# A change to a kernel

A Trainium2 kernel in raw Bass. Each change is traced through the code before it is run; then its result is given, and at the end why.

## The inputs

The reference program's inputs, by name, type and shape:

~~~text
dense_ctx: float32 [2048, 16]
ids: int32 [2048, 39]
tbl_0: float32 [1000, 16]
tbl_1: float32 [125000, 16]
tbl_2: float32 [1250, 16]
tbl_3: float32 [12500, 16]
tbl_4: float32 [125000, 16]
tbl_5: float32 [1000, 16]
tbl_6: float32 [1000, 16]
tbl_7: float32 [125000, 16]
tbl_8: float32 [1250, 16]
tbl_9: float32 [1250, 16]
tbl_10: float32 [125000, 16]
tbl_11: float32 [125000, 16]
tbl_12: float32 [1000, 16]
tbl_13: float32 [12500, 16]
tbl_14: float32 [1250, 16]
tbl_15: float32 [12500, 16]
tbl_16: float32 [1000, 16]
tbl_17: float32 [1000, 16]
tbl_18: float32 [125000, 16]
tbl_19: float32 [1000, 16]
tbl_20: float32 [125000, 16]
tbl_21: float32 [1250, 16]
tbl_22: float32 [12500, 16]
tbl_23: float32 [1250, 16]
tbl_24: float32 [125000, 16]
tbl_25: float32 [1000, 16]
tbl_26: float32 [12500, 16]
tbl_27: float32 [12500, 16]
tbl_28: float32 [1000, 16]
tbl_29: float32 [12500, 16]
tbl_30: float32 [12500, 16]
tbl_31: float32 [1000, 16]
tbl_32: float32 [125000, 16]
tbl_33: float32 [125000, 16]
tbl_34: float32 [1000, 16]
tbl_35: float32 [12500, 16]
tbl_36: float32 [12500, 16]
tbl_37: float32 [12500, 16]
tbl_38: float32 [1000, 16]
W_top1: float32 [272, 512]
b_top1: float32 [512]
W_top2: float32 [512, 256]
b_top2: float32 [256]
W_top3: float32 [256, 1]
L0_rec_w0: float32 [39, 39, 128]
L0_rec_w1: float32 [39, 64, 128]
L0_rec_w2: float32 [39, 64, 128]
L0_rec_b0: float32 [128]
L0_rec_b1: float32 [128]
L0_rec_b2: float32 [128]
~~~

## The kernel

This version passes the check below.

~~~python
import numpy as np
import concourse.bass as bass
from concourse import mybir
from concourse.alu_op_type import AluOpType as ALU
from contextlib import ExitStack
BATCH, FIELDS, DIM = 2048, 39, 16
MAPS = 128
HALF = MAPS // 2
ROWS = 128
GROUPS = BATCH // ROWS
CHAN = DIM // 2
COLS = ROWS * CHAN
BANK = 512
CHUNKS = 2 * GROUPS
SHIFTS = FIELDS // 2 + 1
PER0 = 3
N0 = -(-SHIFTS // PER0)
N1 = -(-FIELDS // 2)
TILES = N1 + N0 + N1
LO = 64
SPLIT = LO + FIELDS
TRIPLE = FIELDS * PER0
PERIODIC = N1 * MAPS
BACK = PERIODIC + TRIPLE + PER0 * (N0 - 1)
PICK_W = BACK + TRIPLE
D1, D2, D3, DENSE = 272, 512, 256, 16
PAIRED = range(0, N1)
SQUARED = range(N1, N1 + N0)
LAST = range(N1 + N0, TILES)
PLAN = "FFFFFFFFFFFFFFFFFFFFFFFFFFFFFFFFFFFFFFFFFFFFFFF"
LAG = 3
SUB = 2
NF, NR, NS = 6, 0, 0
OFFSET = 9
def layer_of(j):
    return 1 if j in PAIRED else 0 if j in SQUARED else 2
def rows_of(j):
    if j in SQUARED:
        u = j - N1
        return FIELDS * min(PER0, SHIFTS - PER0 * u)
    t = j if j in PAIRED else j - N1 - N0
    return HALF * min(2, FIELDS - 2 * t)
def rank(j, kinds):
    return sum(PLAN[i] in kinds for i in range(j))
def earlier(j, kinds, ring):
    mine = rank(j, kinds) % ring
    for i in reversed(range(j)):
        if PLAN[i] in kinds and rank(i, kinds) % ring == mine:
            return 0, i
    for i in reversed(range(TILES)):
        if PLAN[i] in kinds and rank(i, kinds) % ring == mine:
            return 1, i
class Turn:
    def __init__(self, loop, plus):
        self.loop, self.plus = loop, plus
        self.fixed, self.odd = loop is None, plus % 2
    def shift(self, n):
        return Turn(self.loop, self.plus + n)
    def number(self):
        return self.plus
    def real(self):
        return not self.fixed or 0 <= self.plus < CHUNKS
    def count(self, per, plus):
        return self.linear(2 * per, per * self.plus + plus)
    def group(self, per, plus):
        return self.linear(per, per * (self.plus // 2) + plus)
    def linear(self, per, plus):
        return plus if self.fixed else self.loop * per + plus
def turns(engine, emit, loops=GROUPS - 1):
    for j in range(TILES):
        emit(Turn(None, -1), j)
    for p in range(2 * TILES + OFFSET):
        emit(Turn(None, p // TILES), p % TILES)
    with engine.Fori(1, loops) as g:
        for p in range(OFFSET, OFFSET + 2 * TILES):
            emit(Turn(g, p // TILES), p % TILES)
    for p in range(2 * loops * TILES + OFFSET, CHUNKS * TILES + OFFSET):
        emit(Turn(None, p // TILES), p % TILES)
def build(nc, a, out):
    f32, f32r, i32 = mybir.dt.float32, mybir.dt.float32r, mybir.dt.int32
    ACT, AX = mybir.ActivationFunctionType, mybir.AxisListType
    SPLITS = "VG"
    plan_f, plan_r = PLAN.count("F"), TILES - PLAN.count("F")
    first_r = sum(PLAN[j] in SPLITS for j in SQUARED)
    ctx = ExitStack()
    with ctx:
        def sb(name, shape, dt=f32):
            return ctx.enter_context(nc.sbuf_tensor(name, shape, dt))
        def ps(name, banks):
            return ctx.enter_context(nc.psum_tensor(name, [128, banks * BANK], f32))
        def sem(name):
            return ctx.enter_context(nc.semaphore(name))
        spread = sb("spread", [128, N1, COLS])
        w_plain = sb("w_plain", [128, max(plan_f, 1), MAPS])
        w_high = sb("w_high", [128, max(plan_r, 1), MAPS], f32r)
        w_low = sb("w_low", [128, max(plan_r, 1), MAPS], f32r)
        pick = sb("pick", [SPLIT, PICK_W], f32r)
        ident = sb("ident", [128, 128])
        bias = sb("bias", [128, 3])
        mark = sb("mark", [128, 2])
        rows_id = sb("rows_id", [ROWS, FIELDS], i32)
        landed = sb("landed", [ROWS, FIELDS, DIM])
        rows_x = sb("rows_x", [ROWS, FIELDS, DIM])
        x_split = sb("x_split", [SPLIT, COLS], f32r)
        x_thrice = sb("x_thrice", [TRIPLE, COLS])
        maps1 = sb("maps1", [128, COLS])
        direct01 = sb("direct01", [128, COLS])
        direct2 = sb("direct2", [128, COLS])
        sums = sb("sums", [128, 2, 2, ROWS])
        feats = sb("feats", [128, 2, BATCH])
        prod_f = sb("prod_f", [128, NF, COLS])
        if plan_r:
            prod_r = sb("prod_r", [128, NR, COLS])
            high = sb("high", [128, NS, COLS], f32r)
            low = sb("low", [128, NS, COLS], f32r)
        zacc = [ps("zacc_a", 2), ps("zacc_b", 2)]
        maps2 = ps("maps2", 2)
        side = [ps("side_a", 1), ps("side_b", 1)]
        s_const = sem("s_const")
        s_wload = sem("s_wload")
        s_zero = sem("s_zero")
        s_prep = sem("s_prep")
        s_fold = sem("s_fold")
        s_ids = sem("s_ids")
        s_mark = sem("s_mark")
        s_gather = sem("s_gather")
        s_rows = sem("s_rows")
        s_side = sem("s_side")
        s_high = sem("s_high")
        s_low = sem("s_low")
        s_thrice = sem("s_thrice")
        s_spread = sem("s_spread")
        s_prod = sem("s_prod")
        s_square = sem("s_square")
        s_round = sem("s_round")
        s_lowv = sem("s_lowv")
        s_lowg = sem("s_lowg")
        s_mm = sem("s_mm")
        s_z0 = sem("s_z0")
        s_z1 = sem("s_z1")
        s_z2 = sem("s_z2")
        s_sum01 = sem("s_sum01")
        s_sum2 = sem("s_sum2")
        s_feat = sem("s_feat")
        s_mlp = sem("s_mlp")
        s_dense = sem("s_dense")
        s_dense_c = sem("s_dense_c")
        s_h = sem("s_h")
        s_hc = sem("s_hc")
        s_out = sem("s_out")
        def n_kind(turn, j, kinds):
            at_start = sum(PLAN[i] in kinds for i in SQUARED)
            if turn.fixed and turn.number() < 0:
                return rank(j, kinds) - rank(N1, kinds)
            if turn.fixed and turn.number() == CHUNKS - 1 and j in LAST:
                return turn.count(rank(TILES, kinds), rank(j, kinds))
            return turn.count(rank(TILES, kinds), at_start + rank(j, kinds))
        def n_tile(turn, j):
            return n_kind(turn, j, "FVG")
        def n_prod(turn, j):
            return turn.count(2 * N1, j if j in PAIRED else j - N0)
        def n_square(turn, j):
            return turn.shift(1).count(2 * N0, 2 * (j - N1))
        def n_side(turn, use):
            return turn.count(SIDES, use)
        TURN_X, THRICE, SQUARE_X, SPREAD_X = 0, 2, 4, 4 + 2 * N0
        SIDES = SPREAD_X + 2 * N1
        def has(turn, j):
            if j in SQUARED:
                return turn.shift(1).real()
            return turn.real()
        def before(turn, j, kinds, ring):
            back, i = earlier(j, kinds, ring)
            then = turn.shift(-back) if back else turn
            if then.fixed and not has(then, i):
                return before(then, i, kinds, ring) if then.number() >= 0 or i in LAST else None
            return then, i
        def slot(j, kinds, ring):
            return rank(j, kinds) % ring
        staged = spread[:, :, :].rearrange("p t c -> p (t c)")
        st0a = staged[:, 0:N0 * MAPS].rearrange("p (t s) -> p t s", s=MAPS)
        st0b = staged[:, N0 * MAPS:2 * N0 * MAPS].rearrange("p (t s) -> p t s", s=MAPS)
        st1 = staged[:, 2 * N0 * MAPS:(2 * N0 + N1) * MAPS].rearrange("p (t s) -> p t s", s=MAPS)
        st2 = staged[:, (2 * N0 + N1) * MAPS:(2 * N0 + 2 * N1) * MAPS].rearrange("p (t s) -> p t s", s=MAPS)
        st_pick = staged[0:SPLIT, 8192:8192 + PICK_W]
        at = [0]
        def mlp(parts, n):
            at[0] += n
            return staged[0:parts, at[0] - n:at[0]]
        m_w1 = mlp(128, 2 * D2).rearrange("p (t n) -> p t n", t=2)
        m_w1d = mlp(DENSE, D2)
        m_w2 = mlp(128, 4 * D3).rearrange("p (t n) -> p t n", t=4)
        m_w3 = mlp(128, 2)
        m_b1 = mlp(128, 4)
        m_b2 = mlp(128, 2)
        m_dense = mlp(128, GROUPS * DENSE).rearrange("p (g e) -> p g e", e=DENSE)
        m_ctx = mlp(DENSE, BATCH)
        m_h1 = mlp(128, 2 * 4 * BANK).rearrange("p (b t n) -> p b t n", b=2, t=4)
        m_h2 = mlp(128, 2 * 2 * BANK).rearrange("p (b t n) -> p b t n", b=2, t=2)
        m_y = mlp(1, BATCH)
        def mlp_bank(n, m):
            k = 7 * n + m
            return zacc[k % 4 // 2][:, k % 2 * BANK:(k % 2 + 1) * BANK]
        w0, w1, w2 = a["L0_rec_w0"], a["L0_rec_w1"], a["L0_rec_w2"]
        FULL = N1 - 1
        block = ctx.enter_context(nc.Block())
        @block.sync
        def _(sp):
            n_w = 0
            sp.dma_start(st_pick, a["pick"]).then_inc(s_const, 16)
            sp.dma_start(ident[:, :], a["ident"]).then_inc(s_const, 16)
            for n, b in enumerate(("L0_rec_b0", "L0_rec_b1", "L0_rec_b2")):
                sp.dma_start(bias[:, n:n + 1], a[b].rearrange("(p o) -> p o", o=1)).then_inc(s_const, 16)
            for w, st in ((w1, st1), (w2, st2)):
                flat = w.rearrange("h k s -> (h k) s")
                sp.dma_start(st[:, 0:FULL, :], flat[0:FULL * 128, :].rearrange("(t p) s -> p t s", p=128)
                             ).then_inc(s_wload, 16)
                sp.dma_start(st[0:HALF, FULL, :], flat[FULL * 128:, :]).then_inc(s_wload, 16)
            flat = w0.rearrange("h k s -> (h k) s")
            sp.wait_ge(s_zero, 1)
            for u, s, lo, hi in W0_RUNS:
                f, g = (lo - s) % FIELDS, (lo + PER0 * u) % FIELDS
                for st, start in ((st0a, f * FIELDS + g), (st0b, g * FIELDS + f)):
                    if st is st0b and u == s == 0:
                        continue
                    stop = start + (hi - lo - 1) * (FIELDS + 1) + 1
                    sp.dma_start(st[s * FIELDS + lo:s * FIELDS + hi, u, :], flat[start:stop:FIELDS + 1, :]
                                 ).then_inc(s_wload, 16)
            ids = a["ids"]
            sp.dma_start(rows_id[:, :], ids[0:ROWS, :]).then_inc(s_ids, 16)
            with sp.Fori(1, GROUPS) as g:
                sp.wait_ge(s_gather, g * (16 * FIELDS))
                sp.dma_start(rows_id[:, :], ids[bass.ds(g * ROWS, ROWS), :]).then_inc(s_ids, 16)
            sp.wait_ge(s_prod, 2 * N1 * CHUNKS)
            wt1, wt2 = a["W_top1"], a["W_top2"]
            loads = [
                (m_w1[0:HALF, 0, :], wt1[HALF:2 * HALF, :]), (m_w1[HALF:128, 0, :], wt1[0:HALF, :]),
                (m_w1[:, 1, :], wt1[MAPS:2 * MAPS, :]), (m_w1d, wt1[2 * MAPS:D1, :]),
                (m_w2, wt2.rearrange("(t p) n -> p t n", p=128)),
                (m_w3, a["W_top3"].rearrange("(t p) o -> p (t o)", p=128)),
                (m_b1, a["b_top1"].rearrange("(t p) -> p t", p=128)),
                (m_b2, a["b_top2"].rearrange("(t p) -> p t", p=128)),
                (m_dense, a["dense_ctx"].rearrange("(g p) e -> p g e", p=128)),
            ]
            assert len(loads) == MLP_LOADS
            for dst, src in loads:
                sp.dma_start(dst, src, allow_slow_non_contiguous=True).then_inc(s_mlp, 16)
            sp.wait_ge(s_hc, 28)
            sp.dma_start(out.rearrange("b o -> o b"), m_y[0:1, :]).then_inc(s_out, 16)
            sp.wait_ge(s_out, 16)
        @block.gpsimd
        def _(pool):
            tables = [a[f"tbl_{f}"] for f in range(FIELDS)]
            nc.gpsimd.memset(mark[:, :], 0.0).then_inc(s_mark, 1)
            def gather(f):
                nc.gpsimd.indirect_dma_start(
                    out=landed[:, f, :], out_offset=None, in_=tables[f],
                    in_offset=bass.IndirectOffsetOnAxis(ap=rows_id[:, f:f + 1], axis=0),
                ).then_inc(s_gather, 16)
            def emit(turn, j):
                if turn.fixed and turn.number() == -1 and j == 0:
                    pool.wait_ge(s_ids, 16)
                    for f in range(FIELDS):
                        gather(f)
                nxt = turn.shift(3 if turn.odd else 2)
                half = FIELDS // 2 + 1
                f = j if turn.odd else half + j
                if nxt.real() and f < (half if turn.odd else FIELDS):
                    if turn.odd and j == 0:
                        pool.wait_ge(s_ids, nxt.group(16, 16))
                        pool.wait_ge(s_rows, nxt.group(1, 0))
                        pool.wait_ge(s_mark, nxt.group(1, 0))
                        nc.gpsimd.tensor_tensor(mark[:, 0:1], mark[:, 0:1], mark[:, 1:2], ALU.add
                                                ).then_inc(s_mark, 1)
                    gather(f)
                if PLAN[j] == "G" and has(turn, j):
                    s = slot(j, SPLITS, NS)
                    p = slot(j, SPLITS, NR)
                    rows = rows_of(j)
                    pool.wait_ge(s_round, n_kind(turn, j, SPLITS) + 1)
                    was = before(turn, j, SPLITS, NS)
                    if was:
                        pool.wait_ge(s_mm, n_tile(*was) + 1)
                    nc.gpsimd.tensor_tensor(low[0:rows, s, :], prod_r[0:rows, p, :], high[0:rows, s, :],
                                            ALU.subtract).then_inc(s_lowg, 1)
            turns(pool, emit, GROUPS - 2)
        @block.scalar
        def _(act):
            def take(turn, layer):
                z = zacc[(turn.odd + {1: 0, 0: 1, 2: 0}[layer]) % 2]
                b = bias[:, layer:layer + 1]
                if layer == 2:
                    act.wait_ge(s_mm, n_tile(turn, TILES - 1) + 1)
                    if not turn.fixed or turn.number() > 0:
                        act.wait_ge(s_sum2, turn.count(1, 0))
                    nc.scalar.activation(direct2[:, :], z[:, :], ACT.Relu, bias=b).then_inc(s_z2, 1)
                    return
                if layer == 0:
                    act.wait_ge(s_mm, n_tile(turn, N1 + N0 - 1) + 1)
                    if turn.real():
                        act.wait_ge(s_prod, turn.count(2 * N1, N1))
                        act.wait_ge(s_sum01, turn.count(1, 1))
                    to, keep, s = maps1, HALF, s_z0
                else:
                    act.wait_ge(s_mm, n_tile(turn, N1 - 1) + 1)
                    if not turn.fixed or turn.number() > 0:
                        act.wait_ge(s_prod, turn.count(2 * N1, 0))
                        act.wait_ge(s_sum01, turn.count(1, 0))
                    to, keep, s = maps2, 0, s_z1
                nc.scalar.activation(to[0:HALF, :], z[0:HALF, :], ACT.Relu, bias=b[0:HALF, :])
                nc.scalar.activation(to[HALF:128, :], z[0:HALF, :], ACT.Relu, bias=b[0:HALF, :])
                nc.scalar.activation(direct01[keep:keep + HALF, :], z[HALF:128, :], ACT.Relu,
                                     bias=b[HALF:128, :]).then_inc(s, 1)
            def spread_tile(turn, t):
                nxt = turn.shift(1)
                rows = rows_of(t)
                for hf in range(2):
                    use = SPREAD_X + 2 * t + hf
                    act.wait_ge(s_side, n_side(nxt, use) + 1)
                    if turn.real() and hf == 0:
                        act.wait_ge(s_prod, n_prod(turn, N1 + N0 + t) + 1)
                    nc.scalar.activation(spread[0:rows, t, hf * BANK:(hf + 1) * BANK],
                                         side[use % 2][0:rows, :], ACT.Copy).then_inc(s_spread, 1)
            def emit(turn, j):
                nxt, last = turn.shift(1), turn.shift(-1)
                if turn.fixed and turn.number() == -1 and j == 0:
                    act.wait_ge(s_gather, 16 * FIELDS)
                    nc.scalar.activation(rows_x[:, :, :], landed[:, :, :], ACT.Copy).then_inc(s_rows, 1)
                    act.wait_ge(s_const, 16 * 5)
                    act.wait_ge(s_prep, 1)
                    act.wait_ge(s_zero, 2)
                if PLAN[j] in SPLITS and has(turn, j):
                    s, p, rows = slot(j, SPLITS, NS), slot(j, SPLITS, NR), rows_of(j)
                    if j in SQUARED:
                        act.wait_ge(s_square, n_square(turn, j) + 2)
                    else:
                        act.wait_ge(s_prod, n_prod(turn, j) + 1)
                    was = before(turn, j, SPLITS, NS)
                    if was:
                        act.wait_ge(s_mm, n_tile(*was) + 1)
                    nc.scalar.activation(high[0:rows, s, :], prod_r[0:rows, p, :], ACT.Copy
                                         ).then_inc(s_round, 1)
                if nxt.real():
                    if j in (1 + LAG, 3 + LAG):
                        hf = (j - 1 - LAG) // 2
                        act.wait_ge(s_side, n_side(nxt, TURN_X + hf) + 1)
                        nc.scalar.activation(x_split[0:FIELDS, hf * BANK:(hf + 1) * BANK],
                                             side[hf][0:FIELDS, :], ACT.Copy).then_inc(s_high, 1)
                    if j in (8 + LAG, 9 + LAG):
                        hf = j - 8 - LAG
                        act.wait_ge(s_side, n_side(nxt, THRICE + hf) + 1)
                        if turn.real():
                            act.wait_ge(s_square, turn.count(2 * N0, 2 * N0))
                        nc.scalar.activation(x_thrice[:, hf * BANK:(hf + 1) * BANK],
                                             side[hf][0:TRIPLE, :], ACT.Copy).then_inc(s_thrice, 1)
                    if j == N1 + N0 - 1 + LAG:
                        take(turn, 0)
                    t = j - N1 - N0 - LAG
                    if 0 <= t:
                        spread_tile(turn, t)
                if j < LAG and turn.real():
                    spread_tile(last, N1 - LAG + j)
                if j == N1 - 1 + LAG and turn.real():
                    take(turn, 1)
                if j == LAG - 1 and last.real():
                    take(last, 2)
                if j == 40 and not turn.odd and turn.shift(2).real():
                    act.wait_ge(s_gather, turn.group(16 * FIELDS, 2 * 16 * FIELDS))
                    act.wait_ge(s_side, n_side(nxt, TURN_X + 1) + 1)
                    nc.scalar.activation(rows_x[:, :, :], landed[:, :, :], ACT.Copy).then_inc(s_rows, 1)
            turns(act, emit)
            act.wait_ge(s_mlp, 16 * MLP_LOADS)
            for n in range(4):
                act.wait_ge(s_dense, n + 1)
                nc.scalar.activation(m_ctx[:, n * BANK:(n + 1) * BANK], side[n % 2][0:DENSE, :], ACT.Copy
                                     ).then_inc(s_dense_c, 1)
            for n in range(4):
                for m in range(7):
                    act.wait_ge(s_h, 7 * n + m + 1)
                    bank = mlp_bank(n, m)
                    if m < 4:
                        nc.scalar.activation(m_h1[:, n % 2, m, :], bank, ACT.Relu, bias=m_b1[:, m:m + 1]
                                             ).then_inc(s_hc, 1)
                    elif m < 6:
                        nc.scalar.activation(m_h2[:, n % 2, m - 4, :], bank, ACT.Relu, bias=m_b2[:, m - 4:m - 3]
                                             ).then_inc(s_hc, 1)
                    else:
                        nc.scalar.activation(m_y[0:1, n * BANK:(n + 1) * BANK], bank[0:1, :], ACT.Copy
                                             ).then_inc(s_hc, 1)
        @block.vector
        def _(dve):
            nc.vector.memset(st0b[:, 0, :], 0.0).then_inc(s_zero, 1)
            nc.vector.memset(x_split[32:64, :].bitcast(f32), 0.0).then_inc(s_zero, 1)
            dve.wait_ge(s_const, 16 * 5)
            nc.vector.tensor_copy(pick[:, :], st_pick)
            dve.wait_ge(s_wload, 16 * N_WLOADS)
            nc.vector.tensor_tensor(st0a[0:TRIPLE, 0:N0 - 1, :], st0a[0:TRIPLE, 0:N0 - 1, :], st0b[0:TRIPLE, 0:N0 - 1, :],
                                    ALU.add)
            tail = rows_of(N1 + N0 - 1)
            nc.vector.tensor_tensor(st0a[0:tail, N0 - 1, :], st0a[0:tail, N0 - 1, :], st0b[0:tail, N0 - 1, :],
                                    ALU.add).then_inc(s_fold, 1)
            dve.wait_ge(s_fold, 1)
            for j in range(TILES):
                rows = rows_of(j)
                src = (st1[0:rows, j, :] if j in PAIRED else st0a[0:rows, j - N1, :] if j in SQUARED
                       else st2[0:rows, j - N1 - N0, :])
                if PLAN[j] == "F":
                    last = nc.vector.tensor_copy(w_plain[0:rows, rank(j, "F"), :], src)
                else:
                    last = nc.vector.tensor_copy(w_high[0:rows, rank(j, SPLITS), :], src)
            last.then_inc(s_fold, 1)
            dve.wait_ge(s_fold, 2)
            for j in range(TILES):
                rows = rows_of(j)
                src = (st1[0:rows, j, :] if j in PAIRED else st0a[0:rows, j - N1, :] if j in SQUARED
                       else st2[0:rows, j - N1 - N0, :])
                if PLAN[j] != "F":
                    r = rank(j, SPLITS)
                    last = nc.vector.tensor_tensor(w_low[0:rows, r, :], src, w_high[0:rows, r, :], ALU.subtract)
            if plan_r:
                last.then_inc(s_fold, 1)
                dve.wait_ge(s_fold, 3)
            nc.vector.memset(sums[:, :, :, :], 0.0).then_inc(s_prep, 1)
            def low_part(turn, j):
                s, p, rows = slot(j, SPLITS, NS), slot(j, SPLITS, NR), rows_of(j)
                dve.wait_ge(s_round, n_kind(turn, j, SPLITS) + 1)
                was = before(turn, j, SPLITS, NS)
                if was:
                    dve.wait_ge(s_mm, n_tile(*was) + 1)
                nc.vector.tensor_tensor(low[0:rows, s, :], prod_r[0:rows, p, :], high[0:rows, s, :],
                                        ALU.subtract).then_inc(s_lowv, 1)
            def product(turn, j):
                rows = rows_of(j)
                if PLAN[j] == "F":
                    to = prod_f[0:rows, slot(j, "F", NF), :]
                    was = before(turn, j, "F", NF)
                    if was:
                        dve.wait_ge(s_mm, n_tile(*was) + 1)
                else:
                    to = prod_r[0:rows, slot(j, SPLITS, NR), :]
                    was = before(turn, j, SPLITS, NR)
                    if was:
                        k = PLAN[was[1]]
                        dve.wait_ge(s_lowv if k == "V" else s_lowg, n_kind(*was, k) + 1)
                if j in SQUARED:
                    u, nxt = j - N1, turn.shift(1)
                    if u == 0:
                        dve.wait_ge(s_thrice, nxt.count(2, 2))
                    for hf in range(2):
                        use = SQUARE_X + 2 * u + hf
                        dve.wait_ge(s_side, n_side(nxt, use) + 1)
                        nc.vector.tensor_tensor(to[:, hf * BANK:(hf + 1) * BANK], side[use % 2][0:rows, :],
                                                x_thrice[0:rows, hf * BANK:(hf + 1) * BANK], ALU.mult
                                                ).then_inc(s_square, 1)
                    return
                t = j if j in PAIRED else j - N1 - N0
                if j in PAIRED:
                    if t == 0:
                        dve.wait_ge(s_z0, turn.count(1, 1))
                    dve.wait_ge(s_spread, turn.count(2 * N1, 2 * t + 2))
                elif t == 0:
                    dve.wait_ge(s_z1, turn.count(1, 1))
                maps = maps1 if j in PAIRED else maps2
                nc.vector.tensor_tensor(to, spread[0:rows, t, :], maps[0:rows, :], ALU.mult).then_inc(s_prod, 1)
            def channel_sum(turn, which):
                src, ready, done = ((direct01, s_z1, s_sum01), (direct2, s_z2, s_sum2))[which]
                dve.wait_ge(ready, turn.count(1, 1))
                if not turn.odd and (not turn.fixed or turn.number() > 0):
                    dve.wait_ge(s_feat, turn.count(1, 0))
                nc.vector.tensor_reduce(sums[:, which, turn.odd, :],
                                        src[:, :].rearrange("p (d b) -> p b d", b=ROWS), AX.X, ALU.add
                                        ).then_inc(done, 1)
            def feature(turn, which):
                dve.wait_ge((s_sum01, s_sum2)[which], turn.count(1, 1))
                nc.vector.tensor_tensor(feats[:, which, bass.ds(turn.group(ROWS, 0), ROWS)],
                                        sums[:, which, 0, :], sums[:, which, 1, :], ALU.add).then_inc(s_feat, 1)
            def emit(turn, j):
                nxt, last = turn.shift(1), turn.shift(-1)
                if has(turn, j):
                    product(turn, j)
                then, i = (turn, j - SUB) if j >= SUB else (last, j - SUB + TILES)
                if PLAN[i] == "V" and has(then, i):
                    low_part(then, i)
                if nxt.real() and j in (7, 8):
                    hf = j - 7
                    dve.wait_ge(s_high, nxt.count(2, hf + 1))
                    nc.vector.tensor_tensor(x_split[LO:SPLIT, hf * BANK:(hf + 1) * BANK], side[hf][0:FIELDS, :],
                                            x_split[0:FIELDS, hf * BANK:(hf + 1) * BANK], ALU.subtract
                                            ).then_inc(s_low, 1)
                if turn.real() and j == N1 + LAG + 2:
                    channel_sum(turn, 0)
                if turn.real() and turn.odd and j == N1 + LAG + 4:
                    feature(turn, 0)
                if last.real() and j == LAG + 2:
                    channel_sum(last, 1)
                if last.real() and last.odd and j == LAG + 4:
                    feature(last, 1)
            turns(dve, emit)
        @block.tensor
        def _(pe):
            def contract(turn, j):
                layer = layer_of(j)
                z = zacc[(turn.odd + {1: 0, 0: 1, 2: 0}[layer]) % 2]
                rows = rows_of(j)
                of = {1: PAIRED, 0: SQUARED, 2: LAST}[layer]
                first, last = j == of[0], j == of[-1]
                if first and layer == 1:
                    pe.wait_ge(s_z0, turn.count(1, 1))
                    if not turn.fixed or turn.number() > 0:
                        pe.wait_ge(s_z1, turn.count(1, 0))
                if first and layer == 0 and turn.real():
                    if not turn.fixed or turn.number() > 0:
                        pe.wait_ge(s_z2, turn.count(1, 0))
                if first and layer == 2:
                    pe.wait_ge(s_z1, turn.count(1, 1))
                def mm(hf, w, x, start, stop):
                    return nc.tensor.matmul(z[:, hf * BANK:(hf + 1) * BANK], w, x[:, hf * BANK:(hf + 1) * BANK],
                                            start=start, stop=stop)
                if PLAN[j] == "F":
                    if j in SQUARED:
                        pe.wait_ge(s_square, n_square(turn, j) + 2)
                    else:
                        pe.wait_ge(s_prod, n_prod(turn, j) + 1)
                    x = prod_f[0:rows, slot(j, "F", NF), :]
                    for hf in range(2):
                        done = mm(hf, w_plain[0:rows, rank(j, "F"), :], x, first, last)
                else:
                    s, r = slot(j, SPLITS, NS), rank(j, SPLITS)
                    wh, wl = w_high[0:rows, r, :], w_low[0:rows, r, :]
                    pe.wait_ge(s_round, n_kind(turn, j, SPLITS) + 1)
                    for hf in range(2):
                        mm(hf, wl, high[0:rows, s, :], first, False)
                    for hf in range(2):
                        mm(hf, wh, high[0:rows, s, :], False, False)
                    k = PLAN[j]
                    pe.wait_ge(s_lowv if k == "V" else s_lowg, n_kind(turn, j, k) + 1)
                    for hf in range(2):
                        done = mm(hf, wh, low[0:rows, s, :], False, last)
                done.then_inc(s_mm, 1)
            def side_work(turn, j):
                nxt = turn.shift(1)
                if not nxt.real():
                    return
                xh = [x_split[:, hf * BANK:(hf + 1) * BANK] for hf in range(2)]
                if j in (1, 3):
                    hf = (j - 1) // 2
                    if hf == 0:
                        pe.wait_ge(s_rows, nxt.group(1, 1))
                    if turn.real():
                        pe.wait_ge(s_spread, turn.count(2 * N1, 2 * N1 - 1 + hf))
                    for d in range(CHAN // 2):
                        done = nc.tensor.matmul(side[hf][0:FIELDS, d * ROWS:(d + 1) * ROWS],
                                                rows_x[:, :, nxt.odd * CHAN + hf * CHAN // 2 + d], ident[:, :],
                                                start=d == 0, stop=d == CHAN // 2 - 1, skip_group_check=True)
                    done.then_inc(s_side, 1)
                if j in (8, 9):
                    hf = j - 8
                    pe.wait_ge(s_low, nxt.count(2, hf + 1))
                    nc.tensor.matmul(side[hf][0:TRIPLE, :],
                                     pick[:, BACK:BACK + TRIPLE], xh[hf],
                                     start=True, stop=True).then_inc(s_side, 1)
                u = j - N1 + 3
                if 0 <= u < N0:
                    sel = pick[:, PERIODIC + PER0 * u:PERIODIC + PER0 * u + TRIPLE]
                    for hf in range(2):
                        if u == 0:
                            pe.wait_ge(s_thrice, nxt.count(2, hf + 1))
                        else:
                            pe.wait_ge(s_square, nxt.count(2 * N0, 2 * u - 1 + hf))
                        nc.tensor.matmul(side[hf][0:TRIPLE, :], sel, xh[hf],
                                         start=True, stop=True).then_inc(s_side, 1)
                t = j - N1 - N0
                if 0 <= t:
                    for hf in range(2):
                        if t == 0:
                            pe.wait_ge(s_square, nxt.count(2 * N0, 2 * N0 - 1 + hf))
                        else:
                            pe.wait_ge(s_spread, nxt.count(2 * N1, 2 * t - 1 + hf))
                        nc.tensor.matmul(side[hf][:, :], pick[:, t * MAPS:(t + 1) * MAPS], xh[hf],
                                         start=True, stop=True).then_inc(s_side, 1)
            def emit(turn, j):
                if turn.fixed and turn.number() == -1 and j == 0:
                    pe.wait_ge(s_const, 16 * 5)
                    pe.wait_ge(s_prep, 1)
                if has(turn, j):
                    contract(turn, j)
                side_work(turn, j)
            turns(pe, emit)
            pe.wait_ge(s_mlp, 16 * MLP_LOADS)
            for n in range(4):
                if n >= 2:
                    pe.wait_ge(s_dense_c, n - 1)
                for g in range(4):
                    done = nc.tensor.matmul(side[n % 2][0:DENSE, g * ROWS:(g + 1) * ROWS], m_dense[:, 4 * n + g, :],
                                            ident[:, :], start=g == 0, stop=g == 3, skip_group_check=True)
                done.then_inc(s_dense, 1)
            pe.wait_ge(s_feat, 2 * GROUPS)
            pe.wait_ge(s_z2, CHUNKS)
            for n in range(4):
                cols = slice(n * BANK, (n + 1) * BANK)
                for m in range(7):
                    k = 7 * n + m
                    if m == 0:
                        pe.wait_ge(s_dense_c, n + 1)
                    if m in (4, 6):
                        pe.wait_ge(s_hc, k)
                    elif k >= 4:
                        pe.wait_ge(s_hc, k - 3)
                    bank = mlp_bank(n, m)
                    if m < 4:
                        ms = slice(m * 128, (m + 1) * 128)
                        nc.tensor.matmul(bank, m_w1[:, 0, ms], feats[:, 0, cols], start=True, stop=False)
                        nc.tensor.matmul(bank, m_w1[:, 1, ms], feats[:, 1, cols], start=False, stop=False)
                        done = nc.tensor.matmul(bank, m_w1d[:, ms], m_ctx[:, cols], start=False, stop=True)
                    elif m < 6:
                        ms = slice((m - 4) * 128, (m - 3) * 128)
                        for q in range(4):
                            done = nc.tensor.matmul(bank, m_w2[:, q, ms], m_h1[:, n % 2, q, :],
                                                    start=q == 0, stop=q == 3)
                    else:
                        for q in range(2):
                            done = nc.tensor.matmul(bank[0:1, :], m_w3[:, q:q + 1], m_h2[:, n % 2, q, :],
                                                    start=q == 0, stop=q == 1)
                    done.then_inc(s_h, 1)
MLP_LOADS = 9
def w0_runs():
    runs = []
    for j in range(SHIFTS):
        u, s = divmod(j, PER0)
        cuts = sorted({0, s, FIELDS - PER0 * u, FIELDS})
        runs += [(u, s, lo, hi) for lo, hi in zip(cuts, cuts[1:])]
    return runs
W0_RUNS = w0_runs()
N_WLOADS = 4 + 2 * len(W0_RUNS) - sum(u == s == 0 for u, s, _, _ in W0_RUNS)
def selections():
    pick = np.zeros((SPLIT, PICK_W), np.float32)
    for at in (0, LO):
        for f in range(FIELDS):
            pick[at + f, f * HALF:(f + 1) * HALF] = 1.0
            pick[at + f, PERIODIC + f:BACK:FIELDS] = 1.0
            for s in range(PER0):
                pick[at + f, BACK + s * FIELDS + (f + s) % FIELDS] = 1.0
    return pick
def kernel(**inputs):
    import concourse.bacc as _bacc
    from concourse.bass_utils import run_bass_kernel_spmd as _run
    nc = _bacc.Bacc("TRN2", target_bir_lowering=False, num_devices=1)
    arrays, args = {}, {}
    given = {name: np.ascontiguousarray(x) for name, x in inputs.items()}
    given["pick"] = selections()
    given["ident"] = np.eye(128, dtype=np.float32)
    for name, x in given.items():
        arrays[f"in_{name}"] = x
        args[name] = nc.dram_tensor(f"in_{name}", x.shape, mybir.dt.from_np(x.dtype), kind="ExternalInput").ap()
    out = nc.dram_tensor("out", (BATCH, 1), mybir.dt.float32, kind="ExternalOutput").ap()
    build(nc, args, out)
    return _run(nc, [arrays], core_ids=[0]).results[0]["out"]
~~~

## The check

Each version is built for the chip and then run in the instruction-level simulator with its race detector on. The run must end, and the outputs must be finite and agree with the reference within bounds. A version can fail by a data race, a semaphore race, a deadlock, NaN or inf, wrong values, a read of memory that it has not written, or a refusal by the build. The simulator fills memory that was never written with NaN and refuses most reads of bytes that still belong to an earlier tile.

## Change 1, to the kernel above

~~~diff
--- before.py
+++ after.py
@@ -30,7 +30,7 @@
 PLAN = "FFFFFFFFFFFFFFFFFFFFFFFFFFFFFFFFFFFFFFFFFFFFFFF"
 LAG = 3
 SUB = 2
-NF, NR, NS = 6, 0, 0
+NP, NS = 6, 0
 OFFSET = 9
 def layer_of(j):
     return 1 if j in PAIRED else 0 if j in SQUARED else 2
@@ -79,9 +79,10 @@
 def build(nc, a, out):
     f32, f32r, i32 = mybir.dt.float32, mybir.dt.float32r, mybir.dt.int32
     ACT, AX = mybir.ActivationFunctionType, mybir.AxisListType
-    SPLITS = "VG"
+    ALL, SPLITS = "FVG", "VG"
     plan_f, plan_r = PLAN.count("F"), TILES - PLAN.count("F")
     first_r = sum(PLAN[j] in SPLITS for j in SQUARED)
+    kept = nc.dram_tensor("features", (GROUPS, 128, 2 * ROWS), f32, kind="Internal").ap()
     ctx = ExitStack()
     with ctx:
         def sb(name, shape, dt=f32):
@@ -107,10 +108,9 @@
         direct01 = sb("direct01", [128, COLS])
         direct2 = sb("direct2", [128, COLS])
         sums = sb("sums", [128, 2, 2, ROWS])
-        feats = sb("feats", [128, 2, BATCH])
-        prod_f = sb("prod_f", [128, NF, COLS])
+        feat = sb("feat", [128, 2, ROWS])
+        prod = sb("prod", [128, NP, COLS])
         if plan_r:
-            prod_r = sb("prod_r", [128, NR, COLS])
             high = sb("high", [128, NS, COLS], f32r)
             low = sb("low", [128, NS, COLS], f32r)
         zacc = [ps("zacc_a", 2), ps("zacc_b", 2)]
@@ -142,6 +142,8 @@
         s_sum01 = sem("s_sum01")
         s_sum2 = sem("s_sum2")
         s_feat = sem("s_feat")
+        s_kept = sem("s_kept")
+        s_feats = [sem(f"s_feats{n}") for n in range(4)]
         s_mlp = sem("s_mlp")
         s_dense = sem("s_dense")
         s_dense_c = sem("s_dense_c")
@@ -156,7 +158,7 @@
                 return turn.count(rank(TILES, kinds), rank(j, kinds))
             return turn.count(rank(TILES, kinds), at_start + rank(j, kinds))
         def n_tile(turn, j):
-            return n_kind(turn, j, "FVG")
+            return n_kind(turn, j, ALL)
         def n_prod(turn, j):
             return turn.count(2 * N1, j if j in PAIRED else j - N0)
         def n_square(turn, j):
@@ -198,6 +200,7 @@
         m_h1 = mlp(128, 2 * 4 * BANK).rearrange("p (b t n) -> p b t n", b=2, t=4)
         m_h2 = mlp(128, 2 * 2 * BANK).rearrange("p (b t n) -> p b t n", b=2, t=2)
         m_y = mlp(1, BATCH)
+        m_feats = mlp(128, GROUPS * 2 * ROWS).rearrange("p (g w b) -> p g w b", g=GROUPS, w=2)
         def mlp_bank(n, m):
             k = 7 * n + m
             return zacc[k % 4 // 2][:, k % 2 * BANK:(k % 2 + 1) * BANK]
@@ -206,7 +209,8 @@
         block = ctx.enter_context(nc.Block())
         @block.sync
         def _(sp):
-            n_w = 0
+            ids = a["ids"]
+            sp.dma_start(rows_id[:, :], ids[0:ROWS, :]).then_inc(s_ids, 16)
             sp.dma_start(st_pick, a["pick"]).then_inc(s_const, 16)
             sp.dma_start(ident[:, :], a["ident"]).then_inc(s_const, 16)
             for n, b in enumerate(("L0_rec_b0", "L0_rec_b1", "L0_rec_b2")):
@@ -226,8 +230,6 @@
                     stop = start + (hi - lo - 1) * (FIELDS + 1) + 1
                     sp.dma_start(st[s * FIELDS + lo:s * FIELDS + hi, u, :], flat[start:stop:FIELDS + 1, :]
                                  ).then_inc(s_wload, 16)
-            ids = a["ids"]
-            sp.dma_start(rows_id[:, :], ids[0:ROWS, :]).then_inc(s_ids, 16)
             with sp.Fori(1, GROUPS) as g:
                 sp.wait_ge(s_gather, g * (16 * FIELDS))
                 sp.dma_start(rows_id[:, :], ids[bass.ds(g * ROWS, ROWS), :]).then_inc(s_ids, 16)
@@ -243,8 +245,13 @@
                 (m_dense, a["dense_ctx"].rearrange("(g p) e -> p g e", p=128)),
             ]
             assert len(loads) == MLP_LOADS
+            PER = BANK // ROWS
             for dst, src in loads:
                 sp.dma_start(dst, src, allow_slow_non_contiguous=True).then_inc(s_mlp, 16)
+            for n in range(4):
+                sp.wait_ge(s_kept, 16 * PER * (n + 1))
+                sp.dma_start(m_feats[:, PER * n:PER * (n + 1), :, :].rearrange("p g w b -> p g (w b)"),
+                             kept[PER * n:PER * (n + 1), :, :].rearrange("g p c -> p g c")).then_inc(s_feats[n], 16)
             sp.wait_ge(s_hc, 28)
             sp.dma_start(out.rearrange("b o -> o b"), m_y[0:1, :]).then_inc(s_out, 16)
             sp.wait_ge(s_out, 16)
@@ -275,13 +282,13 @@
                     gather(f)
                 if PLAN[j] == "G" and has(turn, j):
                     s = slot(j, SPLITS, NS)
-                    p = slot(j, SPLITS, NR)
+                    p = slot(j, ALL, NP)
                     rows = rows_of(j)
                     pool.wait_ge(s_round, n_kind(turn, j, SPLITS) + 1)
                     was = before(turn, j, SPLITS, NS)
                     if was:
                         pool.wait_ge(s_mm, n_tile(*was) + 1)
-                    nc.gpsimd.tensor_tensor(low[0:rows, s, :], prod_r[0:rows, p, :], high[0:rows, s, :],
+                    nc.gpsimd.tensor_tensor(low[0:rows, s, :], prod[0:rows, p, :], high[0:rows, s, :],
                                             ALU.subtract).then_inc(s_lowg, 1)
             turns(pool, emit, GROUPS - 2)
         @block.scalar
@@ -330,7 +337,7 @@
                     act.wait_ge(s_prep, 1)
                     act.wait_ge(s_zero, 2)
                 if PLAN[j] in SPLITS and has(turn, j):
-                    s, p, rows = slot(j, SPLITS, NS), slot(j, SPLITS, NR), rows_of(j)
+                    s, p, rows = slot(j, SPLITS, NS), slot(j, ALL, NP), rows_of(j)
                     if j in SQUARED:
                         act.wait_ge(s_square, n_square(turn, j) + 2)
                     else:
@@ -338,7 +345,7 @@
                     was = before(turn, j, SPLITS, NS)
                     if was:
                         act.wait_ge(s_mm, n_tile(*was) + 1)
-                    nc.scalar.activation(high[0:rows, s, :], prod_r[0:rows, p, :], ACT.Copy
+                    nc.scalar.activation(high[0:rows, s, :], prod[0:rows, p, :], ACT.Copy
                                          ).then_inc(s_round, 1)
                 if nxt.real():
                     if j in (1 + LAG, 3 + LAG):
@@ -364,11 +371,18 @@
                     take(turn, 1)
                 if j == LAG - 1 and last.real():
                     take(last, 2)
+                if j == 12 and not turn.odd and turn.shift(-2).real():
+                    before_ = turn.shift(-2)
+                    act.wait_ge(s_feat, before_.group(2, 2))
+                    act.dma_start(kept[bass.ds(before_.group(1, 0), 1), :, :].rearrange("g p c -> p (g c)"),
+                                  feat[:, :, :].rearrange("p w b -> p (w b)")).then_inc(s_kept, 16)
                 if j == 40 and not turn.odd and turn.shift(2).real():
                     act.wait_ge(s_gather, turn.group(16 * FIELDS, 2 * 16 * FIELDS))
                     act.wait_ge(s_side, n_side(nxt, TURN_X + 1) + 1)
                     nc.scalar.activation(rows_x[:, :, :], landed[:, :, :], ACT.Copy).then_inc(s_rows, 1)
             turns(act, emit)
+            act.wait_ge(s_feat, 2 * GROUPS)
+            act.dma_start(kept[GROUPS - 1, :, :], feat[:, :, :].rearrange("p w b -> p (w b)")).then_inc(s_kept, 16)
             act.wait_ge(s_mlp, 16 * MLP_LOADS)
             for n in range(4):
                 act.wait_ge(s_dense, n + 1)
@@ -422,25 +436,22 @@
                 dve.wait_ge(s_fold, 3)
             nc.vector.memset(sums[:, :, :, :], 0.0).then_inc(s_prep, 1)
             def low_part(turn, j):
-                s, p, rows = slot(j, SPLITS, NS), slot(j, SPLITS, NR), rows_of(j)
+                s, p, rows = slot(j, SPLITS, NS), slot(j, ALL, NP), rows_of(j)
                 dve.wait_ge(s_round, n_kind(turn, j, SPLITS) + 1)
                 was = before(turn, j, SPLITS, NS)
                 if was:
                     dve.wait_ge(s_mm, n_tile(*was) + 1)
-                nc.vector.tensor_tensor(low[0:rows, s, :], prod_r[0:rows, p, :], high[0:rows, s, :],
+                nc.vector.tensor_tensor(low[0:rows, s, :], prod[0:rows, p, :], high[0:rows, s, :],
                                         ALU.subtract).then_inc(s_lowv, 1)
             def product(turn, j):
                 rows = rows_of(j)
-                if PLAN[j] == "F":
-                    to = prod_f[0:rows, slot(j, "F", NF), :]
-                    was = before(turn, j, "F", NF)
-                    if was:
+                to = prod[0:rows, slot(j, ALL, NP), :]
+                was = before(turn, j, ALL, NP)
+                if was:
+                    k = PLAN[was[1]]
+                    if k == "F":
                         dve.wait_ge(s_mm, n_tile(*was) + 1)
-                else:
-                    to = prod_r[0:rows, slot(j, SPLITS, NR), :]
-                    was = before(turn, j, SPLITS, NR)
-                    if was:
-                        k = PLAN[was[1]]
+                    else:
                         dve.wait_ge(s_lowv if k == "V" else s_lowg, n_kind(*was, k) + 1)
                 if j in SQUARED:
                     u, nxt = j - N1, turn.shift(1)
@@ -472,7 +483,9 @@
                                         ).then_inc(done, 1)
             def feature(turn, which):
                 dve.wait_ge((s_sum01, s_sum2)[which], turn.count(1, 1))
-                nc.vector.tensor_tensor(feats[:, which, bass.ds(turn.group(ROWS, 0), ROWS)],
+                if which == 0 and (not turn.fixed or turn.number() > 1):
+                    dve.wait_ge(s_kept, turn.group(16, 0))
+                nc.vector.tensor_tensor(feat[:, which, :],
                                         sums[:, which, 0, :], sums[:, which, 1, :], ALU.add).then_inc(s_feat, 1)
             def emit(turn, j):
                 nxt, last = turn.shift(1), turn.shift(-1)
@@ -521,7 +534,7 @@
                         pe.wait_ge(s_square, n_square(turn, j) + 2)
                     else:
                         pe.wait_ge(s_prod, n_prod(turn, j) + 1)
-                    x = prod_f[0:rows, slot(j, "F", NF), :]
+                    x = prod[0:rows, slot(j, ALL, NP), :]
                     for hf in range(2):
                         done = mm(hf, w_plain[0:rows, rank(j, "F"), :], x, first, last)
                 else:
@@ -594,14 +607,15 @@
                     done = nc.tensor.matmul(side[n % 2][0:DENSE, g * ROWS:(g + 1) * ROWS], m_dense[:, 4 * n + g, :],
                                             ident[:, :], start=g == 0, stop=g == 3, skip_group_check=True)
                 done.then_inc(s_dense, 1)
-            pe.wait_ge(s_feat, 2 * GROUPS)
             pe.wait_ge(s_z2, CHUNKS)
             for n in range(4):
                 cols = slice(n * BANK, (n + 1) * BANK)
+                x = m_feats[:, n * BANK // ROWS:(n + 1) * BANK // ROWS, :, :]
                 for m in range(7):
                     k = 7 * n + m
                     if m == 0:
                         pe.wait_ge(s_dense_c, n + 1)
+                        pe.wait_ge(s_feats[n], 16)
                     if m in (4, 6):
                         pe.wait_ge(s_hc, k)
                     elif k >= 4:
@@ -609,8 +623,8 @@
                     bank = mlp_bank(n, m)
                     if m < 4:
                         ms = slice(m * 128, (m + 1) * 128)
-                        nc.tensor.matmul(bank, m_w1[:, 0, ms], feats[:, 0, cols], start=True, stop=False)
-                        nc.tensor.matmul(bank, m_w1[:, 1, ms], feats[:, 1, cols], start=False, stop=False)
+                        nc.tensor.matmul(bank, m_w1[:, 0, ms], x[:, :, 0, :], start=True, stop=False)
+                        nc.tensor.matmul(bank, m_w1[:, 1, ms], x[:, :, 1, :], start=False, stop=False)
                         done = nc.tensor.matmul(bank, m_w1d[:, ms], m_ctx[:, cols], start=False, stop=True)
                     elif m < 6:
                         ms = slice((m - 4) * 128, (m - 3) * 128)
~~~

### Trace

**Step 1. Hunks in order.**
- Constants: `NF, NR, NS = 6, 0, 0` becomes `NP, NS = 6, 0`.
- `build` head: `ALL = "FVG"`, and a DRAM tensor `kept` of (16, 128, 256) fp32.
- SBUF: `feats` [128,2,2048] becomes `feat` [128,2,128]. `prod_f` and `prod_r` become `prod` [128,6,1024].
- New semaphores: `s_kept` and four `s_feats`.
- `n_tile` uses `ALL`.
- `m_feats` is a new view in `staged`, 4096 columns.
- SP: the first `ids` load moves to the front, and four loads of `kept` into `m_feats` are added.
- Pool, ACT and DVE split branches use `prod` with `slot(j, ALL, NP)`.
- ACT: a store of `feat` at j == 12 of even turns, plus one after `turns`.
- DVE: `product` has one ring, and `feature` waits on `s_kept` and writes `feat`.
- PE: reads `prod`, drops the `s_feat` wait, waits on `s_feats[n]`, and reads `x[:, :, 0, :]` and `x[:, :, 1, :]`.

**Step 2. The product ring.** N1 = 20, N0 = 7, TILES = 47, and PLAN is 47 letters F. So `rank(j, "FVG")` equals `rank(j, "F")`, and slots are j % 6. Tile 0 of a turn uses slot 0, whose previous user is tile 42 of the turn before; tile 5 follows tile 41; tile 6 follows tile 0. In `product`, `k = PLAN[was[1]]` is always "F", giving `dve.wait_ge(s_mm, n_tile(*was) + 1)`. PE reads `prod[0:rows, slot(j, ALL, NP), :]` after `s_square` or `s_prod`. The slots and waits are unchanged. No G or V branch is reached, so NS = 0 is never a divisor, and `high` and `low` are not named at run time because `plan_r` is 0.

**Step 3. Space.** `feats` shrinks from 16384 to 1024 bytes per partition, and `prod` keeps 24576, so SBUF use falls. Inside `staged` (20480 columns) the mlp views end at 1024, 1536, 2560, 2562, 2566, 2568, 2824, 4872, 8968, 11016 and 13064; `m_feats` then takes 13064 to 17160. It is in range and overlaps no other mlp view.

**Step 4. The moved `ids` load.** `sp.dma_start(rows_id[:, :], ids[0:ROWS, :]).then_inc(s_ids, 16)` is now first. Nothing writes `rows_id` before it, and Pool waits for 16. The loop's reload still waits on `s_gather`. The five `s_const` loads still total 80. `n_w` had no reader.

**Step 5. Which turns store, and into which row?** `turns` emits fixed turns -1, 0, 1 and turn 2 up to j = 8, then g = 1..14, then the rest of turn 30, turn 31 and turn 32 up to j = 8. The test is `j == 12 and not turn.odd and turn.shift(-2).real()`.
- Turn 0: shift gives -2, not real, so no store.
- Turn 2 is `Turn(g=1, 0)`: `before_` is plus -2, and `group(1, 0)` is g - 1 = 0. The wait is `group(2, 2)` = 2g - 2 + 2 = 2.
- g = 8, turn 16: row 7, wait 16.
- Turn 30, fixed: `before_` is 28, row 14, wait 30.
- Turn 32 stops at j = 8, so row 15 comes from the trailing store, after `s_feat` reaches 32.
All sixteen rows are written once each.

**Step 6. Is `feat` complete when stored?** Group 0 gets `feature(turn 1, 0)` at j = 27, then `feature(last, 1)` at turn 2, j = 7. Each increments `s_feat` by one on the DVE, so a value of 2 follows both writes. The store is closed by that wait.

**Step 7. Can the DVE overwrite `feat` during the DMA?** `feature(turn, 0)` holds `dve.wait_ge(s_kept, turn.group(16, 0))` unless it is fixed turn 1. Turn 3 is `Turn(1, 1)`: 16. Turn 17 waits 128. Turn 31 waits 240, after fifteen stores. The write to `feat[:, 1, :]` comes later in the same DVE stream, behind the same wait. The Trainium skill's DMA page says only the full count of 16 means all data has landed, and that two DMAs in flight on one semaphore can fill each other's count. Store g+1 waits for features of group g+1, which wait for 16(g+1) on `s_kept`, so there is never more than one store in flight.

**Step 8. Does the new loop of waits close on itself?** ACT at turn T, j = 12 waits for DVE turn T, j = 7. That DVE step needs `s_sum2`, hence `s_z2` from `take(last, 2)`, issued by ACT at turn T, j = 2, before j = 12. Could the DVE be held before j = 7 by something ACT issues after j = 12? Products 0 to 7 need `s_spread`, whose last pieces ACT issues at j < 3 of turn T, and `s_z0`, issued by turn T-1, j = 29. The `s_mm` wait for the slot's previous user needs PE contracts of earlier tiles, and PE side work needs ACT copies at j = 4 and 6. No edge points forward. The DVE at turn T+1, j = 27 needs the store at T, j = 12, long before. The final store needs DVE turn 32, j = 7, which rests on ACT's `take` at turn 32, j = 2, already issued.

**Step 9. SP's reloads.** SP first passes `s_prod >= 2 * N1 * CHUNKS` = 1280, so the last reads of `spread` are done before `m_feats` overwrites it. The waits on `s_kept` are 64, 128, 192 and 256, with the stores serialized by step 7; four rows land before each load. Each load has its own `s_feats[n]` reaching 16. ACT's trailing store precedes its `s_mlp` wait, and SP has issued the mlp loads regardless, so neither holds the other.

**Step 10. PE's changed reads.** `x` covers groups 4n to 4n+3; `x[:, :, 0, :]` is 4 × 128 = 512 columns in batch order, matching `cols` for `m_ctx`. The first read follows `pe.wait_ge(s_feats[n], 16)`. The removed `s_feat` wait guarded only `feats`; reuse of `zacc` is held by `s_z2` of 32, and the stored rows imply `s_feat` of 32 for n = 3. The moving operand is fp32 SBUF with two free dims, partition from dim 0, at the 512 limit. Whether the builder wants equal ranks against the 2-D bank is not printed; element counts agree.

**Step 11. Shapes of the copies.** `"g p c -> p (g c)"` merges a size-1 g with c. Such a size-1 merge also stands in `"(t p) o -> p (t o)"` of `W_top3`, where strides likewise would not chain. The result is [128, 256] against `feat` as [128, 256]. The reload is [128, 4, 256] on both sides, with w and b contiguous. All are fp32, so HWDGE needs no cast, and 128 partitions spread over 16 engines.

**Step 12. Weighing.** No fault was met. The riskiest new access is the ACT store reading the single `feat` buffer while later features are due; it is closed by `dve.wait_ge(s_kept, turn.group(16, 0))`. Some residual doubt lies in the 3-D moving operand and the register-addressed store at build. The forecast is a pass.

Verdict before the run: it passes the check (chance of passing: 85 in 100).

### Result

The version passed the check.

## Why change 1 passed

A near version failed with a semaphore race:

~~~text
SemaphoreRace: PE (I-5059) waits for semaphore $127 s_feats >= 16, which can be met by SP (I-190) (incremented it to 16) and also by SP (I-194) (incremented it to 48): on hardware the wait may pass after either.
~~~

From that version to this one:

~~~diff
--- before.py
+++ after.py
@@ -144,5 +144,5 @@
         s_feat = sem("s_feat")
         s_kept = sem("s_kept")
-        s_feats = sem("s_feats")
+        s_feats = [sem(f"s_feats{n}") for n in range(4)]
         s_mlp = sem("s_mlp")
         s_dense = sem("s_dense")
@@ -252,5 +252,5 @@
                 sp.wait_ge(s_kept, 16 * PER * (n + 1))
                 sp.dma_start(m_feats[:, PER * n:PER * (n + 1), :, :].rearrange("p g w b -> p g (w b)"),
-                             kept[PER * n:PER * (n + 1), :, :].rearrange("g p c -> p g c")).then_inc(s_feats, 16)
+                             kept[PER * n:PER * (n + 1), :, :].rearrange("g p c -> p g c")).then_inc(s_feats[n], 16)
             sp.wait_ge(s_hc, 28)
             sp.dma_start(out.rearrange("b o -> o b"), m_y[0:1, :]).then_inc(s_out, 16)
@@ -616,5 +616,5 @@
                     if m == 0:
                         pe.wait_ge(s_dense_c, n + 1)
-                        pe.wait_ge(s_feats, 16 * (n + 1))
+                        pe.wait_ge(s_feats[n], 16)
                     if m in (4, 6):
                         pe.wait_ge(s_hc, k)
~~~

The place most easily broken is PE's first read of each quarter of `m_feats`. SP waits for `s_kept` 64, 128, 192 and 256, then issues each load, but no wait separates one load's completion from the next load's issue. Before these loads SP has passed `sp.wait_ge(s_prod, 2 * N1 * CHUNKS)`, by which time most rows of `kept` have probably landed, so several loads can be in flight together.

The near version counted all four on one `s_feats`, with PE waiting for `16 * (n + 1)`. Its message shows the wait for 16 met by I-190, which brought the value to 16, and also by I-194, which brought it to 48; these are likely the first and a later load. The Trainium skill's DMA page gives the rule: a DMA runs on up to 16 engines that finish independently, so two in flight on one semaphore can fill each other's count. PE could then read a quarter not fully landed.

Here `.then_inc(s_feats[n], 16)` and `pe.wait_ge(s_feats[n], 16)` give each load its own count, which only that load can fill. `s_kept` may stay single because `dve.wait_ge(s_kept, turn.group(16, 0))` lets store g+1 start only after store g's full count. `s_mlp` is awaited only at its total, `16 * MLP_LOADS`.

On a chip. No chip run of this version is shown, and a pass in the simulator leaves that open.

The trace in hindsight. The forecast was right. Step 9 decided it with "Each load has its own `s_feats[n]` reaching 16", though it did not say that the four loads can overlap, which is why the separate semaphores matter. Step 7 cited the same DMA rule and applied it correctly to `s_kept`: waits of 16, 128 and 240 at turns 3, 17 and 31. Step 12 ranked the `feat` store as the riskiest access; the near run shows that the reloads were the place that broke.

Step 10 left open whether the builder takes the 3-D moving operand against the 2-D bank, and step 12 the register-addressed store; the pass settles both for this build.

To carry over. When a change adds several DMA loads that are consumed one by one, check whether two can be in flight on one semaphore. If so, an intermediate count does not identify a load; unless the semaphore is awaited only at its total, each needs its own semaphore, or a wait that orders the next load after the full count of the one before.
